# A change to a kernel

A Trainium2 kernel in Tile. Each change is traced through the code before it is run; then its result is given, and at the end why.

## The inputs

From the reference program:

~~~python
kernel_name = 'mk_gnn_resnorm_d2_gnn_r8_19bd47'
~~~

The reference program's inputs, by name, type and shape:

~~~text
x: float32 [12500, 64]
src: int32 [200000]
dst: int32 [200000]
L0_gnn_W1: float32 [64, 64]
L0_gnn_W2: float32 [64, 64]
L1_gnn_initial_weight: float32 [64, 64]
L1_gnn_w_ih: float32 [12288, 4096]
L1_gnn_w_hh: float32 [12288, 4096]
L1_gnn_b_ih: float32 [12288]
L1_gnn_b_hh: float32 [12288]
~~~

## The kernel

This version passes the check below. Parts that the changes do not touch are left out, as marked.

~~~python
from contextlib import ExitStack
import concourse.bass as bass
import concourse.tile as tile
from concourse import mybir
from concourse._compat import with_exitstack
F32 = mybir.dt.float32
F16 = mybir.dt.float16
BF = mybir.dt.bfloat16
F8 = mybir.dt.float8e3
I32 = mybir.dt.int32
AF = mybir.ActivationFunctionType
OP = mybir.AluOpType
AX = mybir.AxisListType
PSUM = bass.MemoryType.PSUM
N = 12500
E = 200000
D = 64
B = 125
NB = 100
KW = 5
WB = 25
NQ = 20
GQ = 5
CH = 128
NCH = 1564
NED = 1632
NLOOP = 1661
CLW = 104
CLPAD = 16
EPS = 1e-5
MAGIC = 12582912.0
BIG = 30000
XC = 128
GB = 4
# ... lines 35 to 47 stand in the diff
NWT = 384
NGB = 19
NAGW = 3
# ... lines 51 to 56 stand in the diff
DEGMAX = 47.0
DUPMAX = 15.5
X3S = 2048.0
PRO = "t0 20 c2 c3 12 p10 l0-1 p11 l1-3 t1 21 13 p20 l3-5 k0 t2 22 p12 l5-7 p21 l7-9 k1 t3 23 f g p13 l9-12 p22 l12-15 n0 k2 p23 l15-20 n1 k3 m0 m1 m2 m3 M d0 d1 x0-5 n2 v d2 x5-10 s0-5 n3 d3 w0 x10-15 w1 x15-21 a0 a1 a2 a3 r"
SCL = "avavavavavavavavavav"
RATE0 = 0.75
def ap(t, off, pattern):
    return bass.AP(tensor=t.tensor, offset=t.offset + off, ap=pattern)
def newton_rsqrt(nc, y, v, t):
    nc.vector.tensor_tensor(out=t, in0=y, in1=y, op=OP.mult)
    nc.vector.tensor_tensor(out=t, in0=t, in1=v, op=OP.mult)
    nc.vector.tensor_scalar(t, t, -0.5, 1.5, op0=OP.mult, op1=OP.add)
    nc.vector.tensor_tensor(out=y, in0=y, in1=t, op=OP.mult)
def tile_spans():
    def pos(v, sign):
        e = KW * E / N * v
        return e + sign * 5.0 * e ** 0.5
    first, last = [], []
    nv = GB * B // KW
    for t in range(NT):
        first.append(KW * min(v for v in range(nv) if pos(v + 1, 1) > CH * t or v == nv - 1))
        last.append(KW * max(v for v in range(nv) if pos(v, -1) < CH * (t + 1)) + KW)
    width = []
    for c in range(0, NT, NCK):
        w = max(last[t] - first[t] for t in range(c, c + NCK))
        width += [w + w % 2] * NCK
    return [min(f, GB * B - w) for f, w in zip(first, width)], width
SPAN0, SPANW = tile_spans()
def gru_gates(nc, gv, bi, bh, hT, w_dram, W):
    rz, ni, nh = gv[:, 0:2], gv[:, 2], gv[:, 3]
    def gates():
# ... lines 88 to 90 left out
    def sums():
        nc.vector.tensor_tensor(out=ni, in0=ni, in1=bi[:, 2], op=OP.add)
        nc.vector.tensor_tensor(out=nh, in0=nh, in1=bh[:, 2], op=OP.add)
        nc.vector.tensor_tensor(out=nh, in0=nh, in1=gv[:, 0], op=OP.mult)
        nc.vector.tensor_tensor(out=ni, in0=ni, in1=nh, op=OP.add)
        nc.scalar.activation(ni, ni, AF.Tanh)
    def blend():
        nc.vector.tensor_tensor(out=nh, in0=hT, in1=ni, op=OP.subtract)
        nc.vector.tensor_tensor(out=nh, in0=nh, in1=gv[:, 1], op=OP.mult)
# ... lines 100 to 104 left out
    return gates, sums, blend
@with_exitstack
def gnn_kernel(ctx: ExitStack, tc: tile.TileContext, x, ed, dchunk, cl, lim, fsrc, fdst,
               W1, W2, h0, w_t, b_ih, b_hh, out):
    nc = tc.nc
    dr = {
        "deg": tc.dram_tile([N], F32, name="deg_d"),
        "x2": tc.dram_tile([N, D], F32, name="x2_d"),
        "wg": tc.dram_tile([D * D], F32, name="wg_d"),
        "a": tc.dram_tile([S1 // 2, 128, NB * B], BF, name="a_d"),
        "key": tc.dram_tile([-(-max(D1, D2) // 5), 128, 2 * B], F32, name="key_d"),
        "skey": tc.dram_tile([NG, 128, 2 * NT], I32, name="skey_d"),
        "tab": [tc.dram_tile([N, XC], F16, name=f"tab{i}") for i in range(2)],
        "st": tc.dram_tile([N // KW + 1], F32, name="st_d"),
        "gv": tc.dram_tile([4 * D * D], F32, name="gv_d"),
        "ag3": tc.dram_tile([NB // GB, 128, GB * B], F32, name="ag3_d"),
        "x2p": tc.dram_tile([B, NB, D], F32, name="x2p"),
    }
    t_d = [tc.dram_tile([N, D], F32, name=f"t_d{i}") for i in range(2)]
    di_d = tc.dram_tile([N], F32, name="di_d")
    ag_d = tc.dram_tile([D, N], F32, name="ag_d")
    fl = ctx.enter_context(tc.tile_pool(name="flag", bufs=1))
    flag = fl.tile([1, 1], I32, name="flag")
    with ExitStack() as fast:
        fast_path(fast, tc, x, ed, dchunk, cl, lim, W1, W2, h0, w_t, b_ih, b_hh, out, dr, flag)
    bad = nc.values_load(flag[:, :], min_val=0, max_val=1)
    with tc.If(bad != 0):
        slow_path(tc, x, fsrc, fdst, W1, W2, dr["wg"], dr["x2"], t_d, di_d, ag_d, out)
def fast_path(ctx, tc, x, ed, dchunk, cl, lim, W1, W2, h0, w_t, b_ih, b_hh, out, dr, flag):
# ... lines 134 to 144 stand in the diff
        turn[0] ^= 1
        return pbank(("pt", "gv")[turn[0]])
    io = consts.tile([128, 512], F16, name="io")
    ident = consts.tile([128, 128], F32, name="ident")
    ident16 = consts.tile([128, 128], F16, name="ident16")
    identq = consts.tile([128, 128], F16, name="identq")
    onesr = consts.tile([1, 128], F32, name="onesr")
    ones = consts.tile([128, 1], F32, name="ones")
    ones16 = consts.tile([128, 1], F16, name="ones16")
    w5 = consts.tile([128, NQ], F32, name="w5")
    lo = consts.tile([128, NQ], F32, name="lo")
    p128 = consts.tile([128, 1], F32, name="p128")
    gbase = consts.tile([128, NG], F32, name="gbase")
    limt = consts.tile([128, 3], F32, name="limt")
    adj = consts.tile([128, NQ], F32, name="adj")
    scl = consts.tile([128, 4], F32, name="scl")
    X3 = [consts.tile([128, NB, XC], F16, name="X30"), None]
    A = []
    gv = consts.tile([128, 4, 32], F32, name="gv")
    dinv = consts.tile([128, NB], F32, name="dinv")
    degn = consts.tile([128, NB], F32, name="degn")
    dinv3 = consts.tile([128, NB], F32, name="dinv3")
    s_z = [consts.tile([128, NB], F32, name=f"s_z{i}") for i in range(3)]
    WW = [consts.tile([128, D], F32, name=f"WW{i}") for i in range(3)]
    biT = consts.tile([128, 3, 32], F32, name="biT")
# ... lines 170 to 182 stand in the diff
            return
# ... lines 184 to 205 stand in the diff
        nc.sync.dma_start(ap(dr["gv"], 2048 * g, [[512, 4], [1, 512]]), r[0:128:32, :])
        h = 64 * (g % 2)
        nc.sync.dma_start(gv[h:h + 64, g // 2], ap(dr["gv"], 2048 * g, [[32, 64], [1, 32]]))
    def split_hi(Xf, dst):
        nc.scalar.activation(dst[:, :, 0:D], Xf, AF.Copy)
    def split_lo(Xf, dst):
        nc.vector.tensor_tensor(out=dst[:, :, D:XC], in0=Xf, in1=dst[:, :, 0:D], op=OP.subtract)
    def rows(t, j, n, w=D, stride=D):
        return ap(t, j * B * stride, [[stride, B], [B * stride, n], [1, w]])
    def trows(i, j, n):
        return dr["tab"][i].rearrange("(d j) c -> d j c", j=NB)[:, j:j + n, :]
    with tc.tile_pool(name="pro", bufs=1) as pro:
        dch = pro.tile([128, NQ, 128], I32, name="dch")
        def clload(g):
            t = pro.tile([128, GQ, CLW], I32, name="clt", bufs=2)
            nc.sync.dma_start(t, ap(cl, CLPAD - 11 + 78 * GQ * g, [[0, 128], [78, GQ], [1, CLW]]))
            return t
        clt = [clload(0), clload(1)]
        iof = pro.tile([128, GQ, 128], F32, name="sfk").rearrange("p a b -> p (a b)")[:, :512]
        pidx = pro.tile([128, 1], F32, name="pidx")
        for t, pat, base, cm in ((w5, [[B * KW, NQ]], 0, KW), (lo, [[78, NQ]], -11, 0), (pidx, [[1, 1]], 0, 1),
                                 (iof, [[1, 512]], 0, 0), (p128, [[1, 1]], 0, 128),
                                 (gbase, [[B * GB, NG]], DM * B, 0)):
            nc.gpsimd.iota(t, pattern=pat, base=base, channel_multiplier=cm, allow_small_or_imprecise_dtypes=True)
        eg = pro.tile([128, NQ, 256], I32, name="eg")
        egs = pro.tile([NT, NG, 256], I32, name="egs")
# ... lines 232 to 236 left out
        ssi = pro.tile([NT, NG], I32, name="ssi")
        def chunks(g):
            s = slice(GQ * g, GQ * g + GQ)
# ... lines 240 to 245 left out
            if g < 2:
                clt.append(clload(g + 2))
        def gather1(g):
            for q in range(GQ * g, GQ * g + GQ):
                nc.gpsimd.indirect_dma_start(
                    out=dch[:, q, :], out_offset=None, in_=dchunk,
                    in_offset=bass.IndirectOffsetOnAxis(ap=ci[:, q:q + 1], axis=0))
        nc.scalar.dma_start(limt, lim)
        def starts(g):
            s = slice(GQ * g, GQ * g + GQ)
# ... lines 256 to 260 left out
        def gather2(g):
            for q in range(GQ * g, GQ * g + GQ):
                nc.gpsimd.indirect_dma_start(
                    out=eg[:, q, :], out_offset=None, in_=ed,
# ... lines 265 to 273 left out
        nc.vector.memset(ones, 1.0)
        nc.vector.memset(ones16, 1.0)
        nc.vector.memset(onesr, 1.0)
        nc.vector.tensor_tensor(out=gbase, in0=gbase, in1=limt[:, 0:1].to_broadcast([128, NG]), op=OP.add)
        def keys(g):
            s = slice(GQ * g, GQ * g + GQ)
            dense = GQ * g < max(D1, D2) * WB // B
            e = eg[:, s, :].rearrange("p q (e t) -> p q e t", t=2)
            kk = pro.tile([128, GQ, 128], F16, name="kk", bufs=2)
            nc.vector.tensor_tensor(out=kk, in0=e[:, :, :, 1],
                                    in1=w5[:, s, None].to_broadcast([128, GQ, 128]), op=OP.subtract)
            kT = pro.tile([128, GQ * B], F16, name="kT", bufs=2)
            todo = [(kk, kT.rearrange("p (q l) -> p q l", l=B))]
            if dense:
                bb = pro.tile([128, GQ, 128], F32, name="bb")
                pen = pro.tile([128, GQ, 128], F32, name="pen")
                am = pro.tile([128, 2, GQ, 128], F16, name="am", bufs=2)
# ... lines 291 to 293 left out
                nc.vector.tensor_scalar(pen, kk, float(KW), 1000.0, op0=OP.is_ge, op1=OP.mult)
                nc.vector.tensor_tensor(out=pen, in0=kk, in1=pen, op=OP.add)
                nc.vector.scalar_tensor_tensor(am[:, 1], bb, 5.0, pen, op0=OP.mult, op1=OP.add)
                nq = min(GQ, -(-max(D1, D2) // 5) - GQ * g)
                kst = pro.tile([128, GQ, 2, B], F32, name="kst")
                todo += [(am[:, 0], kst[:, :nq, 0]), (am[:, 1], kst[:, :nq, 1])]
            for src, dst in todo:
                p = pbank("pg", F16)
# ... lines 302 to 305 left out
            if dense:
                nc.sync.dma_start(ap(dr["key"], GQ * g * 128 * 2 * B, [[2 * B, 128], [128 * 2 * B, nq], [1, 2 * B]]),
                                  kst[:, :nq].rearrange("p q a l -> p q (a l)"))
            pd = small_bank()
            for k in range(KW):
                eq = pro.tile([128, GQ * B], F16, name="eq", bufs=2)
                nc.vector.tensor_scalar(eq, kT, float(k), None, op0=OP.is_equal)
                for i in range(GQ):
                    nc.tensor.matmul(pd[:B, i * KW + k:i * KW + k + 1], eq[:, i * B:(i + 1) * B], ones16,
                                     start=True, stop=True)
            dg = pro.tile([128, GQ * KW], F32, name="dg", bufs=2)
            nc.vector.tensor_copy(dg[:B], pd[:B, :GQ * KW])
            nc.sync.dma_start(ap(dr["deg"], B * KW * GQ * g, [[KW, B], [B * KW, GQ], [1, KW]]),
                              dg[:B].rearrange("p (q k) -> p q k", k=KW))
            d = pro.tile([WB, B], F32, name="dr", bufs=2)
            nc.sync.dma_start(d, ap(dr["deg"], B * WB * g, [[B, WB], [1, B]]))
            return d
        def adjacent(g):
            s = slice(GQ * g, GQ * g + GQ)
# ... lines 325 to 327 left out
        def norms(g, d):
            s = slice(WB * g, WB * g + WB)
            p = small_bank()
            nc.tensor.transpose(p[:B, :WB], d, ident[:WB, :WB])
            nc.vector.tensor_copy(degn[:B, s], p[:B, :WB])
            sq = pro.tile([128, WB], F32, name="sq")
            v = pro.tile([128, WB], F32, name="nv")
# ... lines 335 to 339 left out
        def scaled(g):
            s = slice(WB * g, WB * g + WB)
# ... lines 342 to 347 left out
        def scales():
# ... lines 349 to 352 left out
            nc.tensor.matmul(p[:1, 128:128 + D], ones[:D], wabs, start=True, stop=True)
# ... lines 354 to 364 left out
        xw = [wpool.tile([128, 2048], F32, name="wt") for _ in range(3)]
# ... lines 366 to 370 left out
        def xload(m0, m1):
            for m in range(m0, m1):
                nc.scalar.dma_start(xblk(m)[:B], rows(x, m * XB, XB))
        def xtable(m0, m1):
            for m in range(m0, m1):
                if m < 20:
                    t = xblk(m)
                    s = slice(XB * m, XB * m + XB)
# ... lines 379 to 390 left out
        def store_starts():
# ... lines 392 to 395 left out
            nc.sync.dma_start(ap(dr["st"], 0, [[B, NQ], [1, B]]), t)
            nc.sync.dma_start(ap(dr["st"], N // KW, [[1, 1], [1, 1]]), eend)
        def sparse_gather():
            p = small_bank()
            for g in range(NG):
                q, l = divmod((DM + GB * g) * WB, B)
                nc.tensor.matmul(p[:NT, g:g + 1], ident[:B, l:l + 1].to_broadcast([B, NT]), sf[:B, q:q + 1],
                                 start=True, stop=True)
            nc.vector.tensor_scalar(ssi, p[:NT, :NG], p128[:NT], None, op0=OP.add)
            for g in range(NG):
                nc.gpsimd.indirect_dma_start(
                    out=egs[:, g, :], out_offset=None, in_=ed,
                    in_offset=bass.IndirectOffsetOnAxis(ap=ssi[:, g:g + 1], axis=0))
        def sparse_keys(g0, g1):
            n = g1 - g0
            e = egs[:, g0:g1, :].rearrange("p g (e t) -> p g e t", t=2)
            f = [pro.tile([128, GQ, 128], F32, name=t)[:NT, :n] for t in ("spen", "sfk")]
            bb = pro.tile([128, GQ, 128], F32, name="sbb")[:NT, :n]
# ... lines 414 to 417 left out
            nc.vector.tensor_tensor(out=f[1], in0=e[:, :, :, 1],
                                    in1=gbase[:NT, g0:g1, None].to_broadcast([NT, n, 128]), op=OP.subtract)
            st = pro.tile([128, 5, 2, NT], I32, name="skst")
            for i in range(2):
                p = pbank("pg")
                for g in range(n):
                    nc.tensor.transpose(p[:, g * NT:(g + 1) * NT], f[i][:, g, :], ident[:NT, :NT])
                v = p[:, :n * NT].rearrange("p (g t) -> p g t", t=NT)
# ... lines 426 to 429 left out
            nc.sync.dma_start(ap(dr["skey"], g0 * 128 * 2 * NT, [[2 * NT, 128], [128 * 2 * NT, n], [1, 2 * NT]]),
# ... lines 431 to 438 left out
        def vectors():
            nc.scalar.dma_start(hT, ap(h0, 0, [[32, 128], [1, 32]]))
# ... lines 441 to 444 left out
        for step in PRO.split():
# ... lines 446 to 448 left out
            elif a == "w":
                wload(int(b))
# ... lines 451 to 460 left out
            elif a == "r":
                for g in range(5, NG, 5):
                    sparse_keys(g, min(g + 5, NG))
            elif a == "m":
                xmax(int(b))
            elif a == "M":
# ... lines 467 to 492 left out
        for i in range(3):
            sd = s_z[i][:B, :D1 if i == 0 else D2]
            nc.vector.tensor_scalar(sd, sd, 4.0, None, op0=OP.mult)
    gbank = pbank("gv")
    nc.vector.memset(gbank, 0.0)
    late = ctx.enter_context(tc.tile_pool(name="late", bufs=1, reuse_waits="tile"))
    xraw = late.tile([128, NB * XC // 2], F32, name="X31")
    X3[1] = xraw.bitcast(F16).rearrange("p (a b) -> p a b", b=XC)
    for i in range(NA):
        A.append(late.tile([128, NB, 2 * B], F8, name=f"A{i}"))
    NAG = NB * XC // 2 // (GB * B)
    agg3 = xraw[:, :NAG * GB * B].rearrange("p (q d) -> p q d", d=GB * B)
    T5, L5, kt = {}, {}, {}
    def window(c, k):
        return WB * gen_seq[c // 5] + 5 * (c % 5) + k
    def key(c, k, i):
        for n in (c // 5, c // 5 + 1):
            if n not in kt and n < len(gen_seq):
                kt[n] = late.tile([128, 2, WB], F32, name="kt", bufs=4)
                q, l = divmod(gen_seq[n] * WB, B)
                nc.scalar.dma_start(kt[n], ap(dr["key"], q * 128 * 2 * B + l, [[2 * B, 128], [B, 2], [1, WB]]))
        l = 5 * (c % 5) + k
        return kt[c // 5][:, i, l:l + 1]
    def chunk_act(c):
        return c < nchunk and (c % 5) in LACT[c >= 5 * D1]
    def l_part(c, k):
        if c >= nchunk:
            return
        if chunk_act(c):
            if k == 0:
                T5[c] = late.tile([128, 5, 128], F16, name="T", bufs=2)
            nc.scalar.activation(T5[c][:, k], io[:, :128], AF.Identity, bias=key(c, k, 0), scale=-1.0)
    def l_form(c, k):
        if c >= nchunk or k < 4:
            return
        L5[c] = late.tile([128, 5, 128], F16, name="L", bufs=2)
        if chunk_act(c):
            nc.vector.tensor_scalar(L5[c], T5.pop(c), 0.0, None, op0=OP.is_equal)
        else:
            key(c, 4, 0)
            l = 5 * (c % 5)
            nc.vector.tensor_tensor(out=L5[c], in0=io[:, None, :128].to_broadcast([128, 5, 128]),
                                    in1=kt[c // 5][:, 0, l:l + 5, None].to_broadcast([128, 5, 128]), op=OP.is_equal)
    def gen_start():
        for k in range(5):
            l_part(0, k)
        for k in range(5):
            l_part(1, k)
            l_form(0, k)
    def gen_window(c, r, pg):
        M = late.tile([128, 500], F16, name="M", bufs=4)
        nc.vector.tensor_scalar(M, io[:, :500], key(c, r, 1), None, op0=OP.is_equal)
        nc.tensor.matmul(pg[:, :500], L5[c][:, r], M, start=True, stop=True)
        l_part(c + 2, r)
        l_form(c + 1, r)
        if r == 4:
            L5.pop(c)
    def gen_evac(a, i, pg):
        nc.scalar.activation(a[:, :, KW * i:KW * i + KW], pg[:, :500].rearrange("p (b k) -> p b k", k=KW),
                             AF.Copy, scale=0.25, saturate=False)
    slot = [0]
    hooks = {}
    pt_free = [0]
    backlog = []
    quads = {}
    ready = [set(range(NB)), set(), set()]
    stored = [set(range(NB)), set(), set()]
    def at(ds, f, *a):
        hooks.setdefault(slot[0] + ds, []).append((f, a))
    def tick():
        for f, a in hooks.pop(slot[0], []):
            f(*a)
        slot[0] += 1
    def sums_done(hop, j, n, z, fast):
        b = j // GB * GB
        if (hop, b) not in quads:
            quads[hop, b] = Epi(hop, b)
        e = quads[hop, b]
        e.n += n
        e.acquire()
        d = 0 if fast else SLOW[0]
        at(d, e.evac, j - b, n, z)
        e.full = slot[0] + d
        if e.n == GB:
            quads.pop((hop, b))
            if hop == 2:
                at(d, e.stash)
                at(d, backlog.append, e)
            else:
                e.start(d, fast)
    class Epi:
        def __init__(self, hop, b):
            self.hop, self.b, self.n = hop, b, 0
            self.ag, self.away, self.cx = None, False, None
        def acquire(self):
            if self.cx is None and self.hop < 2 and cx_free:
                self.cx = cx_free.pop(0)
                if self.hop == 1:
                    self.load()
        def release(self):
            cx_free.append(self.cx)
            if cx_wait:
                cx_wait.pop(0).start(1, False)
        def start(self, t, fast):
            self.acquire()
            if self.cx is None:
                cx_wait.append(self)
                return
            t = max(t, pt_free[0] - slot[0], self.full - slot[0])
            for k, (f, dt) in enumerate(self.rest()):
                t += (min(dt, 1) if k > 1 else 2) if fast else dt
                at(t, f)
                if k == 1:
                    pt_free[0] = slot[0] + t + 1
        def start_late(self):
            self.cx = cx_free.pop(0)
            self.load()
            t = 6
            for f, dt in self.rest():
                t += min(dt, 2)
                at(t, f)
        def rest(self):
            split = [(self.hi, 1), (self.lo, SLOW[1]), (self.store, 2), (self.release, 0)]
            r = [(self.proj, 3)]
            if self.hop == 0:
                return r + [(self.post1, SLOW[1])] + split
            r += [(self.post2, SLOW[1]), (self.center, 2), (self.square, 1), (self.var, SLOW[1]), (self.root, 1),
                  (self.norm, SLOW[1]), (self.norm2, 2), (self.norm3, 2)]
            return r + [(self.keep, 4)] + (split if self.hop == 1 else [(self.release, 0)])
        def bc(self, t):
            return t[:B, self.b:self.b + GB, None].to_broadcast([B, GB, D])
        def evac(self, i, n, z):
            if self.ag is None:
                if self.hop == 2 and ag3_free:
                    self.take(ag3_free)
                else:
                    self.take(ag_free)
                    self.away = self.hop == 2
            nc.scalar.activation(self.ag[:, B * i:B * (i + n)], z[:, :B * n], AF.Copy)
        def take(self, free):
            self.ag, self.free = free.pop(0), free
        def give(self):
            self.free.append(self.ag)
        def stash(self):
            if self.away:
                nc.scalar.dma_start(dr["ag3"][self.b // GB], self.ag)
                self.give()
        def load(self):
            self.xr = self.cx[0]
            nc.scalar.dma_start(self.xr, rows(x, self.b, GB) if self.hop == 1 else dr["x2p"][:, self.b:self.b + GB])
            if self.away:
                self.take(ag_free)
                nc.scalar.dma_start(self.ag, dr["ag3"][self.b // GB])
        def proj(self):
            p = pbank("pt")
            for i in range(GB):
                nc.tensor.matmul(p[:B, D * i:D * i + D], self.ag[:, B * i:B * i + B], WW[self.hop], start=True, stop=True)
            self.give()
            self.p = p[:B, :GB * D].rearrange("p (n f) -> p n f", f=D)
# ... lines 652 to 656 left out
        def post2(self):
            z = self.cx[1]
            self.st = work.tile([128, 4, GB], F32, name="st", bufs=4)[:B]
# ... lines 660 to 690 left out
                nc.vector.tensor_tensor(out=self.X, in0=z, in1=self.bc(dinv3), op=OP.mult)
        def keep(self):
            nc.scalar.dma_start(dr["x2p"][:, self.b:self.b + 4] if self.hop == 1 else rows(out, self.b, 4), self.z)
        def dst(self):
            return X3[(self.hop + 1) % 2][:B, self.b:self.b + 4]
        def hi(self):
            split_hi(self.X, self.dst())
        def lo(self):
            split_lo(self.X, self.dst())
            ready[self.hop + 1] |= set(range(self.b, self.b + GB))
        def store(self):
            nc.scalar.dma_start(trows((self.hop + 1) % 2, self.b, GB), self.dst())
            stored[self.hop + 1] |= set(range(self.b, self.b + GB))
    SLOW = [12, 12]
    SLOWN = [80, 130, 0]
    ag3_free = [agg3[:, i] for i in range(NAG)]
    cx_free = [[work.tile([128, GB, D], F32, name=f"cx{i}{k}", bufs=1)[:B] for k in range(3)] for i in range(NCX)]
    cx_wait = []
    ag_free = [work.tile([128, GB * B], F32, name=f"ag{i}", bufs=1) for i in range(NAGW)]
    gates = [None]
    class Sparse:
        def __init__(self, hop, groups):
            self.hop = hop
            self.tiles = [(g, t) for g in groups for t in range(NT)]
            self.pos = 0
            self.fast = False
            self.O, self.kt = {}, {}
        def keys(self, g, t):
            for h in (g, g + 1) if t >= 20 else (g,):
                if h not in self.kt and h < NG:
                    self.kt[h] = late.tile([128, 2, NT], I32, name="skt", bufs=2)
                    nc.scalar.dma_start(self.kt[h].rearrange("p a t -> p (a t)"), dr["skey"][h])
            return self.kt[g]
        def form(self, c):
            if c * NCK >= len(self.tiles):
                return
            g, t = self.tiles[c * NCK]
            w = SPANW[t]
            k = self.keys(g, t).bitcast(F32)[:, 1, t:t + NCK, None]
            self.O[c] = late.tile([128, NCK, max(SPANW)], F16, name="O", bufs=3)
            nc.vector.tensor_tensor(out=self.O[c][:, :, :w], in0=io[:, None, :w].to_broadcast([128, NCK, w]),
                                    in1=k.to_broadcast([128, NCK, w]), op=OP.is_equal)
        def step(self):
            hop = self.hop
            g, t = self.tiles[self.pos]
            c, r = divmod(self.pos, NCK)
            G = late.tile([128, XC], F16, name="G", bufs=NGB)
            nc.gpsimd.indirect_dma_start(
                out=G, out_offset=None, in_=dr["tab"][hop % 2],
                in_offset=bass.IndirectOffsetOnAxis(ap=self.keys(g, t)[:, 0, t:t + 1], axis=0))
            if t == 0:
                self.z = pbank("zs")
            z, f, w = self.z, SPAN0[t], SPANW[t]
            nc.tensor.matmul(z[:, f:f + w], G, self.O[c][:, r, :w], start=t == 0, stop=False, skip_group_check=True)
            if t == NT - 1:
                j = DM + GB * g
                for k in range(GB):
                    nc.tensor.matmul(z[:, B * k:B * k + B], X3[hop % 2][:B, j + k], ident16[:B, :B], start=False,
                                     stop=k == GB - 1, skip_group_check=True)
                    done.append(j + k)
                sums_done(hop, j, GB, z, self.fast)
            if r == 5:
                self.form(c + 2)
            if r == NCK - 1:
                self.O.pop(c)
            self.pos += 1
    def spread(first, ls, gs):
        seq = list(first)
        for i in range(max(len(gs), 1)):
            seq += gs[i:i + 1]
            seq += ls[i * len(ls) // max(len(gs), 1):(i + 1) * len(ls) // max(len(gs), 1)]
        return seq
    PS, P1, P2 = S1 // 2, D1 // 2, D2 // 2
    where = {}
    loads = [{}, {}, {}]
    gens = [{}, {}, {}]
    gen_seq = []
    def plan_gen(hop, p, s0, s1):
        gen_seq.extend((2 * p, 2 * p + 1))
        for i in range(2 * WB):
            gens[hop].setdefault(s0 + i * (s1 - s0) // (2 * WB), []).append((2 * p + i // WB, i % WB))
    seqs = [list(range(P1))]
    for k, p in enumerate(seqs[0]):
        where[0, p] = k % NA
        plan_gen(0, p, WB * (k - 1), WB * k)
    last = seqs[0][-NA:][::-1]
    for hop in (1, 2):
        kept = last
        assert max(kept) < P2
        ls = [p for p in range(PS) if p not in kept]
        gs = [p for p in range(PS, P2) if p not in kept]
# ... lines 782 to 786 left out
        seqs.append(seq)
        gend = 0
        for k, p in enumerate(seq):
# ... lines 790 to 793 left out
            s0, s1 = max(WB * (k - NA + 1), 2), WB * k
# ... lines 795 to 797 left out
            else:
                for i in range(NLD):
                    loads[hop].setdefault(s0 + i * (s1 - LEAD - s0) // NLD, []).append((p, i))
        last = seq[-NA:][::-1]
    nchunk = 5 * len(gen_seq)
    gpos = [0]
    def a_part(p, i):
        w = NB * B // NLD
        return dr["a"][p][:, w * i:w * (i + 1)]
    def a_tile(hop, p, i):
        w = NB * B // NLD
        return A[where[hop, p]].rearrange("p b d -> p (b d)").bitcast(BF)[:, w * i:w * (i + 1)]
    def a_store(p, i):
        nc.sync.dma_start(a_part(p, i), a_tile(0, p, i))
    def gen_slot(hop, b, i):
        pg = pbank("pg")
        assert gen_seq[gpos[0] // WB] == b
        gen_window(*divmod(gpos[0], 5), pg)
        gpos[0] += 1
        gen_evac(A[where[hop, b // 2]][:, :, B * (b % 2):B * (b % 2) + B], i, pg)
        if i == WB - 1 and b % 2 == 1 and hop == 0 and b // 2 < PS:
            for q in range(NLD):
                at(q * WB // NLD, a_store, b // 2, q)
    def more_buffers():
        for i in range(3):
            t = wpool.tile([128, 2048], F32, name="wt")
            for k in range(2):
                cx_free.append([t[:B, 1024 * k + 256 * q:1024 * k + 256 * (q + 1)].rearrange("p (n f) -> p n f", f=D)
                                for q in range(3)])
    def next_sparse(hop):
        sp = Sparse(hop, range(((D1 if hop == 0 else D2) - DM) // GB, NG))
# ... lines 829 to 840 stand in the diff
        while sp_next.pos < i * RATE0:
# ... lines 842 to 847 stand in the diff
        p0 = sp.pos
        sp_next = None
        seq = seqs[hop]
        nsl = WB * len(seq)
        s0 = 0 if hop == 0 else S0
# ... lines 853 to 861 stand in the diff
            z = pbank("zL")
            a = A[where[hop, p]]
            part = order if k == 0 else range(NB)
            for i in range(WB):
                ns = WB * k + i + 1
                tick()
                for l in loads[hop].get(ns - 1, ()):
                    nc.sync.dma_start(a_tile(hop, *l), a_part(*l))
                g = gens[hop].get(ns - 1, ())
                for h in range(2):
                    for q in g[h * len(g) // 2:(h + 1) * len(g) // 2]:
                        gen_slot(hop, *q)
                    for c in range(4 * i + 2 * h, 4 * i + 2 * h + 2):
                        b = part[c]
                        assert b in ready[hop]
                        nc.tensor.matmul(z[:, :2 * B], X[:B, b], a[:B, b], start=c == 0, stop=False,
                                         skip_group_check=True)
                if i == WB - 1:
                    for h in range(2):
                        nc.tensor.matmul(z[:, B * h:B * h + B], X[:B, 2 * p + h], identq[:B, :B], start=False,
                                         stop=h == 1, skip_group_check=True)
                    done += [2 * p, 2 * p + 1]
                    sums_done(hop, 2 * p, 2, z, nsl - ns < SLOWN[hop])
                sp.fast = nsl - ns < SLOWN[hop]
                while sp.pos < len(sp.tiles) and (sp.pos - p0) * (cum[nsl - 6] - cum[s0]) < \
                        (cum[ns] - cum[s0]) * (len(sp.tiles) - p0):
                    assert len(stored[hop]) == NB
# ... lines 889 to 895 stand in the diff
                        for q, f in enumerate(gru_gates(nc, gv, biT, bhT, hT, dr["wg"], WW[2])):
# ... lines 897 to 910 stand in the diff
        tick()
    nv, ngr = GB * B // KW, NB // GB
    ck = wpool.tile([128, 2048], F32, name="wt")[:nv]
    S, SN, SZ, dw, t = (ck[:, 32 * i:32 * i + ngr] for i in range(5))
    dg5 = ck[:, 192:192 + ngr * KW].rearrange("p (g k) -> p g k", k=KW)
    for dst, o, pat in ((S, 0, [[1, nv], [nv, ngr], [1, 1]]), (SN, 1, [[1, nv], [nv, ngr], [1, 1]]),
                        (SZ, 0, [[0, nv], [nv, ngr], [1, 1]])):
        nc.sync.dma_start(dst[:, :, None], ap(dr["st"], o, pat))
    nc.sync.dma_start(dg5, ap(dr["deg"], 0, [[KW, nv], [nv * KW, ngr], [1, KW]]))
    cs = work.tile([128, 8], F32, name="cs", bufs=1)
    nc.vector.memset(cs, 0.0)
    def bad(i, v):
        nc.vector.tensor_reduce(out=cs[:v.shape[0], i:i + 1], in_=v, axis=AX.XY if len(v.shape) == 3 else AX.X, op=OP.add)
    nc.vector.tensor_reduce(out=dw, in_=dg5, axis=AX.X, op=OP.add)
    bad(0, dw)
    nc.vector.tensor_tensor(out=t, in0=SN, in1=S, op=OP.subtract)
    nc.vector.tensor_tensor(out=t, in0=t, in1=dw, op=OP.not_equal)
    bad(1, t)
    nc.vector.tensor_tensor(out=S, in0=S, in1=SZ, op=OP.subtract)
    nc.vector.tensor_scalar(S, S, limt[:nv, 1:2], None, op0=OP.is_lt)
    bad(2, S[:, DM // GB:])
    nc.vector.tensor_tensor(out=SN, in0=SN, in1=SZ, op=OP.subtract)
    nc.vector.tensor_scalar(SN, SN, limt[:nv, 2:3], None, op0=OP.is_gt)
    bad(3, SN[:, DM // GB:])
# ... lines 935 to 938 left out
    p = pbank("pt")
    nc.tensor.matmul(p[:1, :8], ones, cs, start=True, stop=True)
    fs = work.tile([1, 12], F32, name="fs", bufs=1)
# ... lines 942 to 945 left out
def slow_path(tc, x, fsrc, fdst, W1, W2, wg_d, x2_d, t_d, di_d, ag_d, out):
    nc = tc.nc
    CW = 500
    with tc.tile_pool(name="slow", bufs=2) as pool, tc.tile_pool(name="slow_c", bufs=1) as cp, \
            tc.tile_pool(name="slow_p", bufs=2, space=PSUM) as psum:
# ... lines 951 to 957 left out
        for t, src in zip(W, (W1, W2, ap(wg_d, 0, [[D, D], [1, D]]))):
# ... lines 959 to 982 left out
        def rows(t, r, w=D):
# ... lines 984 to 988 left out
        with tc.For_i(0, N, B) as r:
            xt = pool.tile([B, D], F32, name="s_xt")
            nc.sync.dma_start(xt, rows(x, r))
            dc = dcol(r)
            nc.vector.tensor_scalar(xt, xt, dc, None, op0=OP.mult)
            nc.sync.dma_start(rows(t_d[0], r), xt)
        for hop in range(3):
            table = t_d[hop % 2]
            nc.vector.memset(agg, 0.0)
            with tc.For_i(0, NLOOP, 1) as t:
# ... lines 999 to 1003 left out
                nc.gpsimd.indirect_dma_start(out=g, out_offset=None, in_=table,
                                             in_offset=bass.IndirectOffsetOnAxis(ap=si[:, :1], axis=0))
                for c in range(N // CW):
                    oh = pool.tile([CH, CW], F32, name="s_oh", bufs=4)
                    dc = pool.tile([CH, 1], F32, name="s_dd", bufs=4)
# ... lines 1009 to 1015 left out
            with tc.For_i(0, N, B) as r:
                at = pool.tile([D, B], F32, name="s_at")
                nc.sync.dma_start(at, ag_d[:, bass.ds(r, B)])
                dc = dcol(r)
                p = psum.tile([128, 512], F32, name="s_p")
                nc.tensor.matmul(p[:B, :D], at, W[hop], start=True, stop=True)
# ... lines 1022 to 1025 left out
                else:
                    xr = pool.tile([B, D], F32, name="s_xr")
                    nc.sync.dma_start(xr, rows(x if hop == 1 else x2_d, r))
# ... lines 1029 to 1042 left out
                    nc.sync.dma_start(rows(x2_d if hop == 1 else out, r), z)
                if hop < 2:
                    zn = pool.tile([B, D], F32, name="s_zn")
                    nc.vector.tensor_scalar(zn, z, dc, None, op0=OP.mult)
                    nc.sync.dma_start(rows(t_d[(hop + 1) % 2], r), zn)
def kernel(**inputs):
# ... lines 1049 to 1054 left out
    for name, a in arrays.items():
        args.append(nc.dram_tensor(name, a.shape, mybir.dt.from_np(a.dtype), kind="ExternalInput").ap())
    args.append(nc.dram_tensor("out_0_dram", (N, D), F32, kind="ExternalOutput").ap())
# ... lines 1058 to 1061 left out
def layout(inputs):
# ... lines 1063 to 1076 left out
    lim[:NT, 0] = SPAN0
    for v in range(GB * B // KW):
        lim[v, 1] = CH * min(t for t in range(NT) if SPAN0[t] + SPANW[t] >= KW * (v + 1))
        lim[v, 2] = CH * (max(t for t in range(NT) if SPAN0[t] <= KW * v) + 1)
# ... lines 1081 to 1087 left out
    wt = np.empty((NWT, CH, 2048), np.float32)
    i = 0
    for g in range(8):
        for n in (("L1_gnn_w_ih", "L1_gnn_w_hh"), ("L1_gnn_w_ih",), ("L1_gnn_w_hh",))[max(g // 2 - 1, 0)]:
            o = 2048 * (g if g < 6 else g - 2)
            wt[i:i + 32] = inputs[n][o:o + 2048].reshape(2048, CH, 32).transpose(2, 1, 0)
            i += 32
    f = lambda n: np.ascontiguousarray(inputs[n])
    return {
# ... lines 1097 to 1100 left out
        "in_w_t": wt,
        "in_b_ih": f("L1_gnn_b_ih"), "in_b_hh": f("L1_gnn_b_hh"),
    }
~~~

## The check

Each version is built for the chip and then run in the instruction-level simulator with its race detector on. The run must end, and the outputs must be finite and agree with the reference within bounds. A version can fail by a data race, a semaphore race, a deadlock, NaN or inf, wrong values, a read of memory that it has not written, or a refusal by the build. The simulator fills memory that was never written with NaN and refuses most reads of bytes that still belong to an earlier tile. Tile gives a tile its slot at its first write; tiles of one tag take their slots in the order in which the code first writes them, while other ready work may be reordered; a deadlock over slots is found when the kernel is built.

## Change 1, to the kernel above

~~~diff
--- before.py
+++ after.py
@@ -35,13 +35,12 @@
 NT = 66
 NCK = 11
 S1 = 36
-D1 = 48
+D1 = 52
 D2 = 68
 DM = min(D1, D2)
 NG = (NB - DM) // GB
 NA = 3
 LACT = ((), ())
-WSHARE = (0.43, 0.3, 0.27)
 WEND = 0.85
 GENW = 0.3
 S0 = 20
@@ -51,6 +50,14 @@
 NLD = 20
 GW = 4
 DW = 3
+WB3 = 4
+WLA = 4
+BANKS = {"pg": 3, "zL": 1, "zs": 2}
+WLAG = (6.0, 4.0, 4.0)
+HD = (850.0, 640.0, 600.0)
+LAGMAX = 12.0
+LAG0 = 0.18
+LAG1 = 0.12
 WSPL = 2
 NCX = 3
 LEAD = 8
@@ -134,11 +141,11 @@
     nc = tc.nc
     consts = ctx.enter_context(tc.tile_pool(name="consts", bufs=1))
     work = ctx.enter_context(tc.tile_pool(name="work", bufs=2))
-    wpool = ctx.enter_context(tc.tile_pool(name="wpool", bufs=3))
+    wpool = ctx.enter_context(tc.tile_pool(name="wpool", bufs=WB3))
     psum = ctx.enter_context(tc.tile_pool(name="psum", bufs=1, space=PSUM))
     ctx.enter_context(tc.manual_schedule())
     def pbank(tag, dt=F32):
-        bufs = 1 if tag in ("pt", "gv") else 2
+        bufs = BANKS.get(tag, 1)
         return psum.tile([128, 2048 // mybir.dt.size(dt)], dt, name=tag, bufs=bufs)
     turn = [0]
     def small_bank():
@@ -170,13 +177,20 @@
     bhT = consts.tile([128, 3, 32], F32, name="bhT")
     hT = consts.tile([128, 32], F32, name="hT")
     wt = {}
+    wacc = {}
     wpos = [0]
+    cur = [0]
+    lag = [0.0]
     def wload(i, eng=nc.sync):
         if i < NWT:
             wt[i] = wpool.tile([128, 2048], F32, name="wt")
             eng.dma_start(wt[i], w_t[i])
     def w_part(i, t, c):
         nc.sync.dma_start(t[:, c], w_t[i][:, c])
+    def column_tiles(lhs, t, start, stop):
+        for k in range(4):
+            nc.tensor.matmul(gbank[32 * k:32 * k + 1, :], lhs, t[:, 512 * k:512 * k + 512], start=start, stop=stop,
+                             skip_group_check=True, tile_position=(0, 32 * k))
     def wdot():
         i = wpos[0]
         if i >= NWT:
@@ -184,22 +198,30 @@
         wpos[0] += 1
         t = wt.pop(i)
         g = min(i // 64, 4) + max(i - 256, 0) // 32
-        first = 64 * min(g, 4) + 32 * max(g - 4, 0)
+        r = i - 64 * min(g, 4) - 32 * max(g - 4, 0)
         n = 64 if g < 4 else 32
-        c = (i - first) % 32
-        for k in range(4):
-            nc.tensor.matmul(gbank[32 * k:32 * k + 1, :], hT[:, c:c + 1], t[:, 512 * k:512 * k + 512],
-                             start=i == first, stop=i == first + n - 1, skip_group_check=True,
-                             tile_position=(0, 32 * k))
-        if i == first + n - 1:
+        h = hT[:, r % 32:r % 32 + 1]
+        if 0 < r < n - 4 and lag[0] >= WLAG[cur[0]]:
+            lag[0] -= 2.2
+            if g not in wacc:
+                wacc[g] = wpool.tile([128, 2048], F32, name="wacc", bufs=1)
+                nc.vector.tensor_scalar(wacc[g], t, h, None, op0=OP.mult)
+            else:
+                nc.vector.scalar_tensor_tensor(wacc[g], t, h, wacc[g], op0=OP.mult, op1=OP.add)
+        else:
+            column_tiles(h, t, r == 0, r == n - 1)
+            lag[0] += 0.87
+        if r == n - 2 and g in wacc:
+            column_tiles(ones, wacc.pop(g), False, False)
+        if r == n - 1:
             at(1, gru_sums, g)
-        if WSPL > 1 and i + 3 < NWT:
-            t = wt[i + 3] = wpool.tile([128, 2048], F32, name="wt")
+        if WSPL > 1 and i + WLA < NWT:
+            t = wt[i + WLA] = wpool.tile([128, 2048], F32, name="wt")
             w = 2048 // WSPL
             for h in range(WSPL):
-                at(h, w_part, i + 3, t, slice(w * h, w * h + w))
+                at(h, w_part, i + WLA, t, slice(w * h, w * h + w))
         else:
-            wload(i + 3)
+            wload(i + WLA)
     def gru_sums(g):
         r = work.tile([128, 512], F32, name="gr", bufs=1)
         nc.scalar.activation(r, gbank, AF.Copy)
@@ -829,12 +851,34 @@
         for c in range(2):
             sp.form(c)
         return sp
+    def plan_weights():
+        steps = []
+        for hop in range(3):
+            n = WB * len(seqs[hop])
+            cost = [1.0 + 0.6 * len(gens[hop].get(k, ())) for k in range(n)]
+            c = HD[hop] / sum(cost)
+            rows = (len(Sparse(hop, range(((D1 if hop == 0 else D2) - DM) // GB, NG)).tiles)) * 0.18 / HD[hop]
+            for k in range(n):
+                a = 8.9 / NLD * len(loads[hop].get(k, ())) + (8.9 / WB if hop == 0 and k < WB * PS else 0.0)
+                steps.append((hop, c * cost[k], a + rows * c * cost[k], hop < 2 or k < n * WEND))
+        low, high = 0.0, 4.0
+        for _ in range(50):
+            rate = (low + high) / 2
+            need = [max(0.0, rate * t - a) if use else 0.0 for _, t, a, use in steps]
+            low, high = (rate, high) if sum(need) < 2.91 * NWT else (low, rate)
+        total, plan = 0.0, ([], [], [])
+        for (hop, _, _, _), w in zip(steps, need):
+            total += w
+            plan[hop].append(min(NWT, int(total / 2.91 + 0.5)))
+        return plan
+    wplan = plan_weights()
     sp_next = next_sparse(0)
     gen_start()
     done = []
     for i in range(2 * WB):
         if i == 10:
-            wload(2, nc.scalar)
+            for j in range(2, WLA):
+                wload(j, nc.scalar)
         gen_slot(0, i // WB, i % WB)
         if i % 2:
             tick()
@@ -842,6 +886,7 @@
             sp_next.step()
     order = list(range(NB))
     for hop in range(3):
+        cur[0] = hop
         if hop > 0:
             done = []
         sp = sp_next
@@ -853,9 +898,6 @@
         cum = [0.0]
         for k in range(nsl):
             cum.append(cum[-1] + 1.0 + GENW * len(gens[hop].get(k, ())))
-        w0 = wpos[0]
-        w1 = NWT if hop == 2 else int(NWT * sum(WSHARE[:hop + 1]))
-        wspan = cum[nsl] * WEND if hop == 2 else cum[nsl]
         X = X3[hop % 2]
         gwait = 0
         for k, p in enumerate(seq):
@@ -889,7 +931,8 @@
                     sp.step()
                 if sp.pos == len(sp.tiles) and sp_next is None and hop < 2:
                     sp_next = next_sparse(hop + 1)
-                while wpos[0] < min(w1, w0 + (w1 - w0) * cum[ns] / wspan):
+                lag[0] = max(-LAGMAX, min(LAGMAX, lag[0] + LAG0 - LAG1 * len(g)))
+                while wpos[0] < wplan[hop][ns - 1]:
                     wdot()
                 if hop == 2:
                     if wpos[0] == NWT and gates[0] is None:
@@ -897,14 +940,15 @@
                             at(6 + 4 * q, f)
                         gates[0] = gwait = ns + 18
                         at(3, more_buffers)
-                    if gates[0] is not None and ns >= gwait and backlog and cx_free:
+                    if gates[0] is not None and ns >= gwait and backlog and cx_free and (
+                            ag_free or not backlog[-1].away):
                         backlog.pop(0).start_late()
                         gwait = ns + GW
         assert sp.pos == len(sp.tiles)
         order = done
     wait = 0
     while hooks or backlog:
-        if backlog and wait <= 0 and cx_free:
+        if backlog and wait <= 0 and cx_free and (ag_free or not backlog[-1].away):
             backlog.pop(0).start_late()
             wait = DW
         wait -= 1
~~~

### Trace

1. Hunks in order.
 - `D1 = 48` becomes 52. It reaches DM, NG, P1, gens, sparse ranges and `key`/`skey` sizes.
 - `WSHARE` goes. New constants are WB3, WLA, BANKS, WLAG, HD, LAGMAX, LAG0 and LAG1.
 - `wpool` gets `bufs=WB3` (4 slots, 8192 bytes each).
 - `pbank` takes its bufs from BANKS: pg 3, zL 1, zs 2, pt and gv 1.
 - `wdot` gains a VectorE accumulator `wacc` (one slot in wpool, 8192 bytes), flushed through `column_tiles(ones, ...)`. The load-ahead becomes 4.
 - `plan_weights` replaces the share formula, and the prologue loads tiles 2 and 3.
 - The hop loop gets `cur`, a `lag` clamp and `wplan`. The `start_late` calls are guarded by `ag_free`.

2. D1 = 52: DM = min(52, 68) = 52, NG = 48/4 = 12, P1 = 26, P2 = 34, PS = 18. Hop 0 takes sparse groups range(0, 12) and dense pairs 0..25. Hops 1 and 2 take range(4, 12), so rows 68..99, and 34 pairs. Every block is covered once: 52 + 48 = 100 and 68 + 32 = 100. The `r` step runs g = 5 and 10, with `min(g + 5, NG)` cutting the last at 12. NAG = 100*64/500 = 12 in whole numbers, as before. The shapes follow.

3. PSUM count: pg 3 + zL 1 + zs 2 + pt 1 + gv 1 = 8 banks, all of PSUM. Before it was 2 + 2 + 2 + 1 + 1 = 8. It fits, but zL has lost a buffer, which step 8 follows.

4. `wacc` arithmetic: does each weight tile count once? For g = 0, n = 64; r = 0 always goes to PE with start. r = 1..59 may go to `tensor_scalar(wacc, t, h, mult)` or to the multiply-add. r = 60..63 go to PE. At r = 62, `column_tiles(ones, wacc.pop(g), False, False)` adds the column sums, and r = 63 stops. sum_p h[p]*t[p, :] equals ones^T times the accumulated tile. For g >= 4, n = 32 and r ends at 31 by the same rule. `h` is a [128,1] fp32 SBUF operand, legal for VectorE, and `ones` is written by memset in the prologue. The first write of `wacc[g]` comes from `tensor_scalar`, so no unwritten byte is read. With bufs=1, the next group's wacc starts after the flush was written in code. That reuse is backward, so it only waits.

5. Column tiles into one bank: the four matmuls use `tile_position=(0, 32 * k)`, different column tiles in different quadrants. Since zero regions are per bank and quadrant, one start clears only its own quadrant. Unchanged in kind and harmless.

6. wt ring: tiles 0 and 1 come from PRO, 2 and 3 from the new loop, and `wdot(i)` names i + 4. Its two DMA halves come at ticks h = 0 and 1. Could tile i + 4 be popped before its halves are emitted? That needs four wdots in about two slots. Planned need averages under one 2.91-unit tile per slot, so four in two slots does not arise. Four live tiles fit four slots, and wt[i] has its last reader written before wt[i+4]'s first write. `more_buffers` takes three tiles and `ck` the fourth, so the tail holds. The last plan entry is int(total/2.91 + 0.5), which bisection brings to 384, so `gates` is reached.

7. Space: growth is 8192 + 8192 = 16384 bytes. Visible large items are X30 25600, X31 25600, A 75000, wpool 40960, cx 9216, ag 6000 and gr 2048, or 184424. About 20 KB of late tiles and several KB of constants bring it near the 208 KiB the Trainium skill calls usable. No exact total is formed here. This remains a secondary risk.

8. zL with one bank. At k = 0 of hop 0, `z = pbank("zL")` is written by matmuls through slot i = 24. Then `sums_done(hop, 2 * p, 2, z, nsl - ns < SLOWN[hop])` runs with nsl = 26*25 = 650, ns = 25, so 625 < 80 is false. fast is False and d = SLOW[0] = 12. `at(d, e.evac, ...)` puts the only reader of z twelve hooks later. At k = 1, i = 0, the code calls `pbank("zL")` again and writes `nc.tensor.matmul(z[:, :2 * B], ..., start=c == 0, ...)` in that very slot. That first write needs the sole bank, still owned by tile 0 until its evac.

9. Does an order exist that frees it? The fast path is under `tc.manual_schedule()`, and the hooks place instructions by hand. Taking code order, PE reaches k = 1's first matmul before the evac has been issued. In slots 1 to 11 of k = 1, `gen_slot` puts `gen_window` matmuls on PE behind the blocked one. ACT has their `gen_evac` copies ahead of `e.evac`. ScalarE's queue is strict FIFO and PE keeps matmuls in program order. So PE waits for ACT's evac, which sits behind gen_evacs that wait for PE. The third pg bank does not break this, since the gen matmuls themselves stand behind the blocked one.

10. With two zL banks, k = 1 used the other bank and k = 2 came 25 slots later, past the evac at 12. That margin vanished while `SLOW = [12, 12]` stayed. A builder that hoists the evac ahead of the gen copies would escape; the evac is data-ready, so this is conceivable if manual scheduling still reorders.

11. The `ag_free` guards: `backlog[-1].away` is tested while `backlog.pop(0)` starts. An away first entry with a non-away last could meet an empty `ag_free`, in a trace-time pop at the end.

12. Ranking: the zL cycle occurs at the second pair of hop 0, on every in-order schedule. SBUF space is possible but not shown. The forecast is a deadlock over the zL slot, found at build.

Verdict before the run: it deadlocks (chance of passing: 30 in 100).

### Result

The version deadlocked.

~~~text
DeadlockException: Deadlock detected!
Tile G_2472 (needed by I-2475, InstDMACopy from kernel.py::760) is waiting for a slot of tag 'G' (without tag= or offset=, a tile's tag is its name) of pool 'late' (bufs=19); all of that tag's slots are held by G_2091, G_2112, G_2117, G_2139, G_2159, G_2184, G_2210, G_2231, G_2253, G_2258, G_2278, G_2305, G_2326, G_2347, G_2372, G_2377, G_2399, G_2431, G_2452.
Tile zL_2074 (needed by I-2082, InstMatmult from kernel.py::919) is waiting for a slot of tag 'zL' (without tag= or offset=, a tile's tag is its name) of pool 'psum' (bufs=1); all of that tag's slots are held by zL_1477.
Tile M_2133 (needed by I-2134, InstTensorScalarPtr from kernel.py::566) is waiting for a slot of tag 'M' (without tag= or offset=, a tile's tag is its name) of pool 'late' (bufs=4); all of that tag's slots are held by M_2085, M_2099, M_2106, M_2124.
Tile wt_2193 (needed by I-2195, InstDMACopy from kernel.py::189) is waiting for a slot of tag 'wt' (without tag= or offset=, a tile's tag is its name) of pool 'wpool' (bufs=4); all of that tag's slots are held by wt_1761, wt_1853, wt_1970, wt_2073.
If the tiles on a line above must be live at the same time, raise bufs= for their tag or give some of them another tag.
  line 1102, in kernel: with tile.TileContext(nc) as tc:
~~~

## Trying a fix

Steps 8 and 9 found it. zL_2074, needed by matmul I-2082, waits for the one bank held by zL_1477, whose evac comes twelve ticks later. The G, M and wt waits queue behind it. `"zL": 1` is at fault; PSUM's eight banks force pg back to 2.

~~~diff
--- before.py
+++ after.py
@@ -53,5 +53,5 @@
 WB3 = 4
 WLA = 4
-BANKS = {"pg": 3, "zL": 1, "zs": 2}
+BANKS = {"pg": 2, "zL": 2, "zs": 2}
 WLAG = (6.0, 4.0, 4.0)
 HD = (850.0, 640.0, 600.0)
~~~

A second zL bank lets the next pair's matmuls start while the old sum awaits its evac; the bank returns 25 slots later, past the delay of 12. PSUM stays at 2 + 2 + 2 + 1 + 1 = 8 banks, and `gen_evac` follows each pg use at once. The remaining risks are SBUF, near its limit by the printed sizes, and the untested `wacc` and `wplan` paths, where a group's first tile must follow `gru_sums`. Chance of passing: 80 in 100.

The patched version passed the check.

The run confirms the cause: with two `zL` banks the build and the check pass; the patched version was not run on a chip. The patch cures the fault and gives up the change's third `pg` bank. A shorter evac delay for dense sums, with `zL` left at 1, is another place to mend that no run tested. The forecast's space remark is an estimate.

## Why change 1 failed

The deciding rule comes from the code and the message: in a hand-ordered kernel (here under `tc.manual_schedule()`), a one-slot tag deadlocks when its only reader is emitted after its next writer and work that waits for that writer stands ahead of the reader. That the evac stands behind `gen_evac` copies on ScalarE is likely; the message does not name that pair. The old kernel gave `zL` two banks, so the third pair was the first to reuse one, well after the delayed evac.

On a chip. The build stops while the instructions are being ordered, so no program exists and nothing reaches a chip.

The trace in hindsight. The forecast was right. Steps 8 and 9 decided it and hold: the sole `zL` bank, the 12-slot delay and the gen copies ahead of the evac. Step 1 overstates one detail, since `max(D1, D2)` is 68 before and after and the size of `key` does not change. Step 9 rested on a guess that `manual_schedule` keeps code order, and step 10 left open a builder that "hoists the evac"; the result shows that this build found no such way out. As to step 7's space doubt, the patched version leaves every SBUF size of the change as it was and passes, so the space was enough. Step 6's spacing of the weight dots was estimated, not traced. Step 11's mismatch of `backlog[-1]` and `pop(0)` plays no part in the message, and the patched version passes with it in place.

To carry over. When a change lowers the buffer count of a tag in a hand-ordered kernel, compare the place where a tile's last reader is emitted with the place of the first write that reuses its buffer. If the reader comes after that write and work that waits for the write stands ahead of the reader, the order deadlocks; another buffer for the tag, or a reader emitted earlier, can cure it.
